# A change to a kernel

A Trainium2 kernel in raw Bass. Each change is traced through the code before it is run; then its result is given, and at the end why.

## The inputs

From the reference program:

~~~python
kernel_name = 'mk_gnn_ffn_d1_gnn_r8_29f4da'
_drawn_inputs = setup_inputs
def setup_inputs(seed: int=0):
    np.random.seed(seed)
    _w = jnp.asarray
    def _rec_inputs():
        import jax
        import jax.numpy as jnp
        _gk = jax.random.key(seed)
        x = -6.415e-05 + 1 * jax.random.normal(jax.random.fold_in(_gk, 1), (1250, 1024), jnp.float32)
        src = jax.random.randint(jax.random.fold_in(_gk, 2), (40000,), 0, 1250, jnp.int32)
        dst = jax.random.randint(jax.random.fold_in(_gk, 3), (40000,), 0, 1250, jnp.int32)
        _o = jnp.argsort(dst, stable=True)
        src = src[_o]
        dst = dst[_o]
        return (x, src, dst)
    x, src, dst = _rec_inputs()
    def _L0_gnn_setup():
        import jax, jax.numpy as jnp
        import numpy as np
        N_NODES = 1250
        N_EDGES = 20000
        DIM = 1024
        key = jax.random.key(seed)
        k1, k2, k3 = jax.random.split(key, 3)
        x = jax.random.normal(k1, (N_NODES, DIM), dtype=jnp.float32)
        edge_index = jax.random.randint(k2, (2, N_EDGES), 0, N_NODES, dtype=jnp.int64)
        W = jax.random.normal(k3, (DIM, DIM), dtype=jnp.float32) * (1.0 / np.sqrt(DIM))
        b = jnp.zeros((DIM,), dtype=jnp.float32)
        return {'x': x, 'edge_index': edge_index, 'W': W, 'b': b}
    _L0_gnn_all = _L0_gnn_setup()
    _L0_gnn_in = {k: v for k, v in _L0_gnn_all.items() if k in ('W', 'b')}
    del _L0_gnn_all
    def _L0_ffn_setup():
        import jax, jax.numpy as jnp
        import numpy as np
        B, N, DIM = (2, 256, 1024)
        HEADS, DIM_HEAD, EXPERTS = (8, 64, 8)
        SCALE = DIM_HEAD ** (-0.5)
        key = jax.random.key(seed)
        ks = jax.random.split(key, 6)
        dim_inner = HEADS * DIM_HEAD
        return {'x': jax.random.normal(ks[0], (B, N, DIM), jnp.float32), 'w_q': jax.random.normal(ks[1], (DIM, dim_inner), jnp.float32) * 0.02, 'w_k': jax.random.normal(ks[2], (DIM, dim_inner), jnp.float32) * 0.02, 'w_gate': jax.random.normal(ks[3], (DIM, HEADS * EXPERTS), jnp.float32) * 0.02, 'value_experts': jax.random.normal(ks[4], (EXPERTS, HEADS, DIM, DIM_HEAD), jnp.float32) * 0.02, 'output_experts': jax.random.normal(ks[5], (EXPERTS, HEADS, DIM_HEAD, DIM), jnp.float32) * 0.02}
    _L0_ffn_all = _L0_ffn_setup()
    _L0_ffn_in = {k: v for k, v in _L0_ffn_all.items() if k in ('w_q', 'w_k', 'w_gate', 'value_experts', 'output_experts')}
    del _L0_ffn_all
    return {'x': x, 'src': src, 'dst': dst, 'L0_gnn_W': _L0_gnn_in['W'], 'L0_gnn_b': _L0_gnn_in['b'], 'L0_ffn_w_q': _L0_ffn_in['w_q'], 'L0_ffn_w_k': _L0_ffn_in['w_k'], 'L0_ffn_w_gate': _L0_ffn_in['w_gate'], 'L0_ffn_value_experts': _L0_ffn_in['value_experts'], 'L0_ffn_output_experts': _L0_ffn_in['output_experts']}
def setup_inputs(seed=0):
    import zlib
    import numpy as np
    out = dict(_drawn_inputs(seed))
    spreads = {'L0_gnn_b': (0.0, 0.1)}
    factors = {'L0_ffn_w_q': 8.0,
     'L0_ffn_w_k': 8.0,
     'L0_ffn_w_gate': 4.557,
     'L0_ffn_value_experts': 4.481,
     'L0_ffn_output_experts': 4.522}
    for name, (base, spread) in spreads.items():
        noise = np.random.default_rng([zlib.crc32(name.encode()), seed]).standard_normal(out[name].shape)
        drawn = base * np.exp(spread * noise) if base else spread * noise
        out[name] = jnp.asarray(drawn.astype(out[name].dtype))
    for name, factor in factors.items():
        out[name] = (out[name] * factor).astype(out[name].dtype)
    return out
~~~

## The kernel

This version passes the check below. Parts that the changes do not touch are left out, as marked.

~~~python
from contextlib import ExitStack
import concourse.bass as bass
from concourse import mybir
F32 = mybir.dt.float32
F32R = mybir.dt.float32r
BF16 = mybir.dt.bfloat16
FP16 = mybir.dt.float16
I32 = mybir.dt.int32
U16 = mybir.dt.uint16
ALU = mybir.AluOpType
ACT = mybir.ActivationFunctionType
AX_X = mybir.AxisListType.X
P = 128
N = 1250
D = 1024
E = 40000
HEADS, DH, EXPERTS = 8, 64, 8
PAIRS = HEADS // 2
TILES = -(-N // P)
NP = TILES * P
QUADS = TILES // 2
LAST = N - (TILES - 1) * P
KT = D // P
HALF = 512
SCALE = DH ** -0.5
LN_EPS = 1e-5
NEG = -3.0e38
GROUP = 512
SUB = GROUP // P
GROUPS = -(-E // GROUP)
FULL_GROUPS = E // GROUP
REST = E - FULL_GROUPS * GROUP
BLOCK = 32
BLOCKS = NP // BLOCK
KEYS = BLOCK * TILES
BLOCK_KEY = 1024
OH_SLOTS = 2
PART = SUB // OH_SLOTS
POOL_SUBS = 1
M_SLOTS = 3
RING, RAW = 10, 4
SLOTS = {
# ... lines 43 to 46 left out
    "QK": [8, 9, 4, 5],
    "O0": [0, 1, 2, 3, 6, 7, 8, 9],
# ... lines 49 to 55 stand in the diff
    first, before, held, n = {}, {}, {}, 0
    for stage in stages:
        first[stage] = n
        for k, slot in enumerate(SLOTS[stage[0]]):
# ... lines 60 to 63 left out
CHUNK_FIRST, CHUNK_BEFORE = plan_chunks()
# ... lines 65 to 85 left out
def build(nc, x, src, dst, gnn_w, gnn_b, w_q, w_k, w_gate, value_experts, output_experts, out):
    with ExitStack() as ctx:
        def sem(name):
            return ctx.enter_context(nc.semaphore(name))
        base = (nc.sbuf_base + 63) // 64 * 64
        limit = nc.sbuf_usable_end
        def at(name, offset, shape, dtype):
            size = mybir.dt.size(dtype)
            for s in shape[1:]:
                size *= s
            assert base + offset + size <= limit, (name, base + offset + size, limit)
            return nc.alloc_sbuf_tensor_at(name, shape, dtype, offset=base + offset)
        class Region:
            def __init__(self, start):
                self.next = start
            def put(self, name, shape, dtype):
                t = at(name, self.next, shape, dtype)
                size = mybir.dt.size(dtype)
                for s in shape[1:]:
                    size *= s
# ... lines 106 to 115 stand in the diff
        ident_b = r.put("ident_b", [P, P], BF16)
        causal = r.put("causal", [P, 2, 2 * P], BF16)
        rank = r.put("rank", [P, EXPERTS], F32)
        ones = r.put("ones", [P, BLOCKS], F32)
        mv = r.put("mv", [P, TILES, 2], F32)
        rstd = r.put("rstd", [P, TILES], F32)
        nt = r.put("nt", [P, 4, TILES], F32)
        stats = r.put("stats", [P, 2, 6], F32)
        dinv = r.put("dinv", [P, TILES], F32)
# ... lines 125 to 131 stand in the diff
        a_at = r.next
        a_u16 = r.put("a_u16", [P, TILES, NP], U16)
        oh_at = r.next
        onehot = r.put("onehot", [P, OH_SLOTS, PART, P + KEYS], BF16)
# ... lines 136 to 139 left out
        srel = r.put("srel", [P, SUB], F32)
# ... lines 141 to 146 stand in the diff
        e_src = r.put("e_src", [GROUPS, GROUP], I32)
        e_t0 = r.put("e_t0", [GROUPS, GROUP], I32)
# ... lines 149 to 160 left out
        over_t = r.put("over_t", [BLOCKS, 2, GROUPS], F32)
        table_f = r.put("table_f", [BLOCKS, 3], F32)
# ... lines 163 to 177 stand in the diff
        kl_st = [r.put(f"kl_st{s}", [P, NP], F32R) for s in range(2)]
# ... lines 179 to 183 left out
        top = r.put("top", [P, TILES, HEADS * EXPERTS], F32)
        gate = r.put("gate", [P, TILES, HEADS], F32)
        shared_at = r.next
# ... lines 187 to 193 left out
        mask = r.put("mask", [P, 2, EXPERTS, P], BF16)
        q_lo_at = r.next
# ... lines 196 to 208 stand in the diff
        topT_dram = nc.dram_tensor("topT_dram", [HEADS * EXPERTS, NP], BF16).ap()
        consts = sem("consts")
        filled = sem("filled")
# ... lines 212 to 217 left out
        table_in = sem("table_in")
        raw_in = [sem(f"raw_in{i}") for i in range(RAW)]
# ... lines 220 to 226 stand in the diff
        ln_done = sem("ln_done")
        xT_pe = sem("xT_pe")
        xT_hi_done = sem("xT_hi_done")
        xT_lo_done = sem("xT_lo_done")
        h_pe = sem("h_pe")
        h_done = sem("h_done")
        key_ready = sem("key_ready")
        dst_ready = sem("dst_ready")
        held = sem("held")
        srel_ready = sem("srel_ready")
        src_ready = sem("src_ready")
# ... lines 238 to 256 stand in the diff
        topT_out = sem("topT_out")
# ... lines 258 to 262 left out
        qk_lo = sem("qk_lo")
# ... lines 264 to 267 left out
        neg_done = sem("neg_done")
        exp_done = sem("exp_done")
# ... lines 270 to 285 left out
        def cols(t, width=P):
            return slice(t * width, (t + 1) * width)
        def load_chunks(eng, stage, p, begin=0, end=KT):
# ... lines 289 to 315 left out
        def split_hi(act, stage, p, begin=0, end=KT):
            for k, place in list(enumerate(SLOTS[stage]))[begin:end]:
                slot, times = chunk_raw(stage, p, k)
                wait(act, raw_in[slot], times * 16)
                wait(act, chunk_used, chunk_before(stage, p, k))
                act.activation(ring_hi[:, place, :], raw[:, slot, :], ACT.Copy).then_inc(chunk_hi, 1)
        def split_lo(dve, stage, p, begin=0, end=KT):
            for k, place in list(enumerate(SLOTS[stage]))[begin:end]:
                slot, times = chunk_raw(stage, p, k)
                wait(dve, chunk_hi, chunk_number(stage, p, k) + 1)
                dve.tensor_tensor(ring_lo[:, place, :], raw[:, slot, :], ring_hi[:, place, :],
                                  ALU.subtract).then_inc(chunk_lo, 1)
# ... lines 328 to 333 left out
        def three(pe, acc_ap, w_hi, w_lo, m_hi_ap, m_lo_ap, start, stop):
            return [pe.matmul(acc_ap, w_hi, m_hi_ap, start=start, stop=False),
                    pe.matmul(acc_ap, w_hi, m_lo_ap, start=False, stop=False),
                    pe.matmul(acc_ap, w_lo, m_hi_ap, start=False, stop=stop)]
        @block.sync
        def _(sp):
            sp.wait_ge(filled, 3)
            for to, of in ((e_dst, dst), (e_dst_hi, dst), (e_src, src)):
# ... lines 342 to 367 stand in the diff
                sp.dma_start(x1_dram[cols(t), :], xres[:, t % 2, :]).then_inc(x1_out[t % 2], 16)
            for t in range(TILES):
# ... lines 370 to 376 stand in the diff
                    sp.wait_ge(filled, 5)
                    sp.dma_start(xres[0:LAST, t % 2, :], x[t * P:N, :]).then_inc(xres_in[t % 2], 16)
            store_x1(TILES - 2)
# ... lines 380 to 390 stand in the diff
                    sp.wait_ge(pv_pe, (2 * p) * 15)
                if m == 0 and not isinstance(p, int):
                    sp.wait_ge(q_in, 32 * p + 32)
                sp.wait_ge(x1_out[t % 2], (5 + (p - 1) * 10 + m // 2) * 16)
                rows = LAST if t == TILES - 1 else P
                sp.dma_start(acc[0:rows, t % 2, :], x1_dram[t * P:t * P + rows, cols(n, HALF)]).then_inc(acc_in[t % 2], 16)
# ... lines 397 to 401 left out
            def moe(p, to):
# ... lines 403 to 406 left out
                for m in range(2 * TILES):
# ... lines 408 to 411 left out
                    if not last and m == TILES:
                        load_chunks(sp, "VB", p, 0, RAW)
# ... lines 414 to 421 stand in the diff
                load_chunks(sp, "VA", p)
                load_chunks(sp, "QK", p)
                moe(p, x1_dram)
            moe(PAIRS, out)
            for i in range(2):
                sp.wait_ge(x1_out[i], (5 + PAIRS * 10) * 16)
# ... lines 428 to 492 left out
        def _(act):
            def sqrt_of(w, n):
                act.wait_ge(ln_var, n)
                act.activation(nt[:, 1, 0:w], nt[:, 0, 0:w], ACT.Sqrt).then_inc(ln_sqrt, 1)
            def xT_hi_part(t, n):
                act.wait_ge(xT_pe, n + 1)
                b = 2 * (n % 2)
                act.activation(xT_hi[:, :, cols(t)], bank[:, b:b + 2, :].rearrange("p b (k c) -> p (b k) c", c=P),
                               ACT.Copy).then_inc(xT_hi_done, 1)
            def h_part(n, t):
# ... lines 503 to 547 stand in the diff
                wait(act, pT_pe, 15 * g + (i // 2) * (i // 2 + 1) // 2)
                act.activation(prob[:, i % 2, 0:w], bank[:, 2:5, :].rearrange("p b c -> p (b c)")[:, 0:w], ACT.Exp,
                               bias=rowstat[:, 0, i % 2:i % 2 + 1], scale=SCALE,
                               accum_out=rowstat[:, 1, i % 2:i % 2 + 1]).then_inc(exp_done, 1)
            def pT_hi_parts(g, s, q):
# ... lines 553 to 559 stand in the diff
                    wait(act, pv_pe, n - 1)
                    act.activation(pT_hi[:, b, :], bank[:, 5 + b, :], ACT.Copy).then_inc(pT_hi_done, 1)
# ... lines 562 to 604 left out
            def moe(p, following=None):
# ... lines 606 to 609 left out
                split_hi(act, "O1", p, 2)
                for m in range(TILES + 2, 2 * TILES):
# ... lines 612 to 621 stand in the diff
                attention(2 * p - 1, 1, ("QK", p))
# ... lines 623 to 635 left out
            split_hi(act, "O0", PAIRS)
# ... lines 637 to 652 stand in the diff
                    last = three(pe, acc_ap, xT_hi[:, k, cols(t)], xT_lo[:, k, cols(t)],
# ... lines 654 to 660 stand in the diff
                    return
                g, s, q = ready
# ... lines 663 to 698 left out
            pe.wait_ge(table_ready, 2)
# ... lines 700 to 774 stand in the diff
                if stage == "VB" and t < 2:
                    pe.wait_ge(acc_done, 20 * p + 19 + t)
                dense(stage, p, t, bank[:, t % 2, :], values_pe, ready)
# ... lines 778 to 795 left out
            def values_and_attention(gv, stage, p, ga, sa):
                for t in range(TILES):
                    if ga is not None:
                        sim_row(ga, sa, t)
# ... lines 800 to 805 stand in the diff
                    else:
                        wait(pe, pT_lo_done, 30 * p)
                        wait(pe, o_done, 10 * p)
                    for j in range(2):
                        place = SLOTS["QK"][2 * m + j]
                        pe.wait_ge(chunk_lo, chunk_number("QK", p, 2 * m + j) + 1)
# ... lines 812 to 820 left out
            def moe(p):
                pe.wait_ge(picked_done, 2 * TILES * PAIRS if isinstance(p, int) else 20 * p + 10)
                for n in range(2):
                    stage = f"O{n}"
                    for t in range(TILES):
                        m = 20 * p + TILES * n + t
                        pe.wait_ge(acc_done, m - 1)
                        for e in range(EXPERTS):
# ... lines 829 to 838 left out
                            if t == TILES - 1 and e == 4:
                                of_three[0].then_inc(chunk_used, 1)
                            if e % 4 == 3:
                                last.then_inc(m_used, 1)
                            elif t == TILES - 1:
# ... lines 844 to 851 stand in the diff
                qk(p, (2 * p - 1, 1, QUADS - 1))
# ... lines 853 to 862 left out
        def _(dve):
# ... lines 864 to 919 left out
            def ln_chain(ins):
                ln[0] += 1
# ... lines 922 to 935 stand in the diff
                ln[0] += 2
# ... lines 937 to 963 stand in the diff
                with dve.Fori(0, count) as i:
                    g = (first + i).with_bounds(min_val=0, max_val=GROUPS - 1)
                    dve.wait_ge(dst_ready, OH_SLOTS * (past + i) + 1)
                    dve.tensor_scalar(krel[:, :], keyT[:, bass.ds(g, 1), :].rearrange("p a s -> p (a s)"),
                                      key_offset[:, b:b + 1], None, ALU.add).then_inc(key_ready, 1)
                    for slot in range(OH_SLOTS):
                        dve.wait_ge(onehot_used, OH_SLOTS * (past + i) + slot + 1)
# ... lines 971 to 973 left out
                        dve.wait_ge(key_ready, past + i + 1)
                        for s in range(PART):
# ... lines 976 to 1007 stand in the diff
                b = 2 * (t % 2)
                dve.scalar_tensor_tensor(out=y[:, :], in0=bank[:, b:b + 2, :].rearrange("p b c -> p (b c)"),
                                         scalar=dinv[:, t:t + 1], in1=bias[:, :], op0=ALU.mult,
                                         op1=ALU.add).then_inc(agg_read, 1)
                dve.wait_ge(agg_read, t + 1)
                dve.wait_ge(xres_in[t % 2], 16 * (t // 2 + 1))
                dve.scalar_tensor_tensor(out=tile, in0=y[:, :], scalar=0.0, in1=tile, op0=ALU.max,
# ... lines 1015 to 1025 stand in the diff
            of_max = gate[:, :, :].rearrange("p t h -> p (t h)").unsqueeze(2).broadcast_to(flat)
# ... lines 1027 to 1029 left out
            chain(dve.tensor_tensor(g_t[:, :, :], g_all[:, :, :], of_max, ALU.is_equal), gate_step)
# ... lines 1031 to 1038 stand in the diff
                    dve.wait_ge(chunk_used, chunk_number("VA", p + 1, 0))
# ... lines 1040 to 1044 left out
                dve.tensor_tensor(mul, bank[:, t % 2, :].rearrange("p (e c) -> p e c", e=EXPERTS), hot,
                                  ALU.mult).then_inc(picked_done, 1)
# ... lines 1047 to 1117 left out
            def qk_lo_parts(p, m):
                for s in range(2):
                    part = slice(s * DH, (s + 1) * DH)
                    dve.wait_ge(qk_hi, 4 * p + 2 * m + s + 1)
                    hi, lo = ((q_st[s], q_lo), (kh_st[s], kl_st[s]))[m]
                    b = 2 + 3 * m
                    dve.tensor_tensor(lo[part, :], bank[part, b:b + 3, :].rearrange("p b c -> p (b c)")[:, 0:NP],
                                      hi[part, :], ALU.subtract).then_inc(qk_lo, 1)
            def moe_half(p, half, following=None):
# ... lines 1127 to 1147 left out
                for t in range(TILES):
# ... lines 1149 to 1155 left out
                    if t == TILES - 2 and following:
                        split_lo(dve, *following, 0, 2)
# ... lines 1158 to 1169 stand in the diff
                split_lo(dve, "VA", p)
# ... lines 1171 to 1207 left out
~~~

## The check

Each version is built for the chip and then run in the instruction-level simulator with its race detector on. The run must end, and the outputs must be finite and agree with the reference within bounds. A version can fail by a data race, a semaphore race, a deadlock, NaN or inf, wrong values, a read of memory that it has not written, or a refusal by the build. The simulator fills memory that was never written with NaN and refuses most reads of bytes that still belong to an earlier tile.

## Change 1, to the kernel above

~~~diff
--- before.py
+++ after.py
@@ -49,7 +49,7 @@
     "O1": [4, 5, 0, 1, 2, 3, 6, 7],
     "VB": [8, 9, 0, 1, 2, 3, 6, 7],
 }
-FIRST = [("W0", 0), ("W1", 0), ("G", 0), ("VA", 0), ("QK", 0), ("VB", 0)]
+FIRST = [("W0", 0), ("W1", 0), ("G", 0), ("QK", 0), ("VA", 0), ("VB", 0)]
 EACH = ["VA", "QK", "O0", "O1", "VB"]
 def plan_chunks():
     stages = FIRST + [(s, p) for p in range(1, PAIRS) for s in EACH] + [("O0", PAIRS), ("O1", PAIRS)]
@@ -106,10 +106,11 @@
                 self.next += -(-size // 32) * 32
                 return t
         r = Region(0)
-        wide_at = 0
         xT_hi = r.put("xT_hi", [P, KT, NP], F32R)
         xT_lo = r.put("xT_lo", [P, KT, NP], F32R)
+        ring_hi_at = r.next
         ring_hi = r.put("ring_hi", [P, RING, HALF], F32R)
+        ring_lo_at = r.next
         ring_lo = r.put("ring_lo", [P, RING, HALF], F32R)
         raw = r.put("raw", [P, RAW, HALF], F32)
         ident = r.put("ident", [P, P], F32)
@@ -125,7 +126,19 @@
         rowstat = r.put("rowstat", [P, 4, 2], F32)
         scratch = r.put("scratch", [P, 8], F32)
         z = r.next
-        a_f = at("a_f", wide_at, [P, TILES, NP], F32)
+        h_hi = at("h_hi", 0, [P, TILES, D], F32R)
+        h_lo = at("h_lo", 4 * TILES * D, [P, TILES, D], F32R)
+        xin_place = (RING - 2) * HALF * 4
+        xin = [at("xin0", ring_hi_at + xin_place, [P, D], F32), at("xin1", ring_lo_at + xin_place, [P, D], F32)]
+        r = Region(ring_hi_at)
+        a_hi = r.put("a_hi", [P, 2, TILES, P], F32R)
+        a_lo = r.put("a_lo", [P, 2, TILES, P], F32R)
+        assert r.next <= ring_lo_at
+        a_sum_f = at("a_sum_f", ring_lo_at, [P, NP], F32)
+        r = Region(ring_lo_at)
+        xres = r.put("xres", [P, 2, D], F32)
+        y = r.put("y", [P, D], F32)
+        bias = r.put("bias", [P, D], F32)
         r = Region(z)
         h_at = z
         h = r.put("h", [P, TILES, D], F32)
@@ -141,6 +154,7 @@
         zeros_b = r.put("zeros_b", [P, KEYS], BF16)
         key_offset = r.put("key_offset", [P, BLOCKS], F32)
         table_row = r.put("table_row", [1, BLOCKS * 3], I32)
+        a_sum = r.put("a_sum", [P, NP], U16)
         r = Region(h_at)
         e_dst = r.put("e_dst", [GROUPS, GROUP], I32)
         e_dst_hi = r.put("e_dst_hi", [GROUPS, GROUP], I32)
@@ -163,15 +177,6 @@
         table_i = r.put("table_i", [BLOCKS, 3], I32)
         iota_f = r.put("iota_f", [P, KEYS], F32)
         assert r.next <= a_at
-        r = Region(a_at)
-        xin = r.put("xin", [P, 3, D], F32)
-        r = Region(a_at)
-        xres = r.put("xres", [P, 2, D], F32)
-        y = r.put("y", [P, D], F32)
-        bias = r.put("bias", [P, D], F32)
-        assert r.next <= oh_at
-        r = Region(oh_at)
-        a_sum = r.put("a_sum", [P, NP], F32)
         r = Region(z)
         q_st = [r.put(f"q_st{s}", [P, NP], F32R) for s in range(2)]
         kh_st = [r.put(f"kh_st{s}", [P, NP], F32R) for s in range(2)]
@@ -196,13 +201,13 @@
         acc = r.put("acc", [P, 2, HALF], F32)
         r = Region(q_lo_at)
         q_lo = r.put("q_lo", [P, NP], F32R)
-        r = Region(z)
-        x2in = r.put("x2in", [P, 3, D], F32)
+        r = Region(shared_at + 4 * 2 * HALF)
         logitT = r.put("logitT", [HEADS * EXPERTS, NP], F32)
         g_all = r.put("g_all", [P, TILES * HEADS, EXPERTS], F32)
         g_t = r.put("g_t", [P, TILES * HEADS, EXPERTS], F32)
         g_m = r.put("g_m", [P, TILES * HEADS], F32)
-        topT = r.put("topT", [HEADS * EXPERTS, NP], BF16)
+        assert r.next <= q_lo_at
+        topT = at("topT", shared_at + 4 * 2 * HALF, [HEADS * EXPERTS, NP], BF16)
         bank = ctx.enter_context(nc.psum_tensor("bank", [P, 8, HALF], F32))
         table_dram = nc.dram_tensor("table_dram", [BLOCKS * 3], I32).ap()
         x1_dram = nc.dram_tensor("x1_dram", [NP, D], F32).ap()
@@ -220,7 +225,7 @@
         chunk_hi = sem("chunk_hi")
         chunk_lo = sem("chunk_lo")
         chunk_used = sem("chunk_used")
-        xin_in = [sem(f"xin_in{i}") for i in range(3)]
+        xin_in = [sem(f"xin_in{i}") for i in range(2)]
         ln_step = sem("ln_step")
         ln_var = sem("ln_var")
         ln_sqrt = sem("ln_sqrt")
@@ -238,19 +243,21 @@
         onehot_used = sem("onehot_used")
         block_pe = sem("block_pe")
         block_done = sem("block_done")
-        a_ready = sem("a_ready")
-        a_diag = sem("a_diag")
-        a_step = sem("a_step")
+        a_loops = sem("a_loops")
         a_summed = sem("a_summed")
+        sum_ready = sem("sum_ready")
+        h_hi_done = sem("h_hi_done")
+        h_lo_done = sem("h_lo_done")
+        a_hi_done = sem("a_hi_done")
+        a_lo_done = sem("a_lo_done")
         deg_pe = sem("deg_pe")
-        h_scaled = sem("h_scaled")
+        dinv_done = sem("dinv_done")
         agg_pe = sem("agg_pe")
         agg_read = sem("agg_read")
         xres_in = [sem(f"xres_in{i}") for i in range(2)]
         bias_in = sem("bias_in")
         x1_ready = sem("x1_ready")
         x1_out = [sem(f"x1_out{i}") for i in range(2)]
-        x2_in = [sem(f"x2_in{i}") for i in range(3)]
         gate_pe = sem("gate_pe")
         gate_act = sem("gate_act")
         gate_step = sem("gate_step")
@@ -342,26 +349,27 @@
                 sp.dma_start(to[0:FULL_GROUPS, :], of[0:FULL_GROUPS * GROUP].rearrange("(g q) -> g q", q=GROUP)).then_inc(edges_in, 16)
                 sp.dma_start(to[FULL_GROUPS:GROUPS, 0:REST], of[FULL_GROUPS * GROUP:E].rearrange("(g q) -> g q", g=1)).then_inc(edges_in, 16)
             def load_x(t):
-                if t >= 3:
-                    sp.wait_ge(xT_pe, t - 2)
+                if t >= 2:
+                    sp.wait_ge(xT_pe, t - 1)
                 if t < TILES - 1:
-                    sp.dma_start(xin[:, t % 3, :], x[cols(t), :]).then_inc(xin_in[t % 3], 16)
+                    sp.dma_start(xin[t % 2][:, :], x[cols(t), :]).then_inc(xin_in[t % 2], 16)
                 else:
                     sp.wait_ge(filled, 4)
-                    sp.dma_start(xin[0:LAST, t % 3, :], x[t * P:N, :]).then_inc(xin_in[t % 3], 16)
-            for t in range(3):
+                    sp.dma_start(xin[t % 2][0:LAST, :], x[t * P:N, :]).then_inc(xin_in[t % 2], 16)
+            for t in range(2):
                 load_x(t)
             load_chunks(sp, "W0", 0)
             sp.wait_ge(table_done, 1)
             sp.dma_start(table_dram.rearrange("(b c) -> b c", c=3), table_i[:, :]).then_inc(table_out, 16)
             sp.wait_ge(table_out, 16)
             sp.dma_start(table_row[:, :], table_dram.rearrange("(a n) -> a n", a=1)).then_inc(table_in, 16)
-            for t in range(3, TILES):
+            for t in range(2, TILES):
                 load_x(t)
             load_chunks(sp, "W1", 0)
             load_chunks(sp, "G", 0)
-            sp.wait_ge(a_summed, 1)
-            sp.wait_ge(a_ready, TILES)
+            load_chunks(sp, "QK", 0, 0, 3)
+            sp.wait_ge(chunk_used, CHUNK_FIRST["G", 0])
+            sp.wait_ge(deg_pe, 1)
             sp.dma_start(bias[:, :], gnn_b.rearrange("(a n) -> a n", a=1).broadcast_to([P, D])).then_inc(bias_in, 16)
             def store_x1(t):
                 sp.wait_ge(x1_ready, t + 1)
@@ -370,7 +378,7 @@
                 if t >= 2:
                     store_x1(t - 2)
                     sp.wait_ge(x1_out[t % 2], 16 * (t // 2))
-                    sp.wait_ge(ln_var, TILES + t)
+                    sp.wait_ge(ln_done, TILES + t - 1)
                 if t < TILES - 1:
                     sp.dma_start(xres[:, t % 2, :], x[cols(t), :]).then_inc(xres_in[t % 2], 16)
                 else:
@@ -380,11 +388,6 @@
             store_x1(TILES - 1)
             for i in range(2):
                 sp.wait_ge(x1_out[i], 16 * TILES // 2)
-            sp.wait_ge(agg_pe, TILES)
-            for t in range(TILES):
-                if t >= 3:
-                    sp.wait_ge(xT_pe, TILES + t - 2)
-                sp.dma_start(x2in[:, t % 3, :], x1_dram[cols(t), :]).then_inc(x2_in[t % 3], 16)
             def sums_in(p, m):
                 t, n = m % TILES, m // TILES
                 if m == 0:
@@ -414,8 +417,8 @@
                     if not last and m == 2 * TILES - 1:
                         load_chunks(sp, "VB", p, RAW)
                     sums_out(p, m, to)
+            load_chunks(sp, "QK", 0, 3)
             load_chunks(sp, "VA", 0)
-            load_chunks(sp, "QK", 0)
             load_chunks(sp, "VB", 0)
             sp.wait_ge(topT_out, 16)
             with sp.Fori(1, PAIRS) as p:
@@ -503,45 +506,69 @@
                 u = n * TILES + t
                 wait_dense(act, h_pe, f"W{n}", 0, n, t)
                 act.activation(h[:, t, cols(n, HALF)], bank[:, 4 + u % 2, :], ACT.Copy).then_inc(h_done, 1)
+            def block_part(b):
+                act.wait_ge(block_pe, b + 1)
+                act.activation(a_u16[:, :, cols(b, BLOCK)],
+                               bank[:, 6 + b % 2, 0:KEYS].rearrange("p (d s) -> p s d", s=TILES),
+                               ACT.Copy).then_inc(block_done, 1)
+            def a_hi_part(t):
+                if t == 0:
+                    act.wait_ge(a_loops, TILES)
+                    act.wait_ge(chunk_used, CHUNK_FIRST["G", 0])
+                if t >= 2:
+                    act.wait_ge(agg_pe, t - 1)
+                act.activation(a_hi[:, t % 2, :, :], a_u16[:, :, cols(t)], ACT.Copy).then_inc(a_hi_done, 1)
             split_hi(act, "W0", 0)
+            for t in range(2):
+                sqrt_of(1, t + 1)
+            xT_hi_part(0, 0)
             act.wait_ge(table_done, 1)
             act.wait_ge(table_out, 16)
+            for u in range(2 * TILES):
+                n, t = u // TILES, u % TILES
+                if u + 1 < TILES:
+                    xT_hi_part(u + 1, u + 1)
+                if u == TILES - 1:
+                    act.wait_ge(xT_pe, TILES)
+                    split_hi(act, "W1", 0, 0, 2)
+                block_part(2 * u)
+                h_part(n, t)
+                if u == TILES - 1:
+                    split_hi(act, "W1", 0, 2)
+                if u + 2 < TILES:
+                    sqrt_of(1, u + 3)
+                block_part(2 * u + 1)
+            act.wait_ge(a_summed, TILES)
+            act.wait_ge(chunk_used, CHUNK_FIRST["G", 0])
+            act.activation(a_sum_f[:, :], a_sum[:, :], ACT.Copy).then_inc(sum_ready, 1)
+            a_hi_part(0)
+            sqrt_of(TILES, TILES + 1)
+            act.wait_ge(dinv_done, 1)
             for t in range(TILES):
-                sqrt_of(1, t + 1)
-                xT_hi_part(t, t)
-                if t >= 1:
-                    h_part(0, t - 1)
-            h_part(0, TILES - 1)
-            split_hi(act, "W1", 0)
-            for t in range(TILES):
-                h_part(1, t)
-                for b in range(t * BLOCKS // TILES, (t + 1) * BLOCKS // TILES):
-                    act.wait_ge(block_pe, b + 1)
-                    act.activation(a_u16[:, :, cols(b, BLOCK)],
-                                   bank[:, 6 + b % 2, 0:KEYS].rearrange("p (d s) -> p s d", s=TILES),
-                                   ACT.Copy).then_inc(block_done, 1)
-            act.wait_ge(block_done, BLOCKS)
-            for t in range(TILES):
-                act.activation(a_f[:, t, :], a_u16[:, t, :], ACT.Copy).then_inc(a_ready, 1)
-            sqrt_of(TILES, TILES + 1)
+                act.activation(h_hi[:, t, :], h[:, t, :], ACT.Copy, scale=dinv[:, t:t + 1]).then_inc(h_hi_done, 1)
+            a_hi_part(1)
             for t in range(TILES):
                 sqrt_of(1, TILES + 2 + t)
-            split_hi(act, "G", 0)
+                if t + 2 < TILES:
+                    a_hi_part(t + 2)
             for t in range(TILES):
                 xT_hi_part(t, TILES + t)
+            split_hi(act, "G", 0)
+            split_hi(act, "QK", 0, 0, 2)
             act.wait_ge(gate_pe, 1)
-            act.activation(logitT[:, :], bank[0:HEADS * EXPERTS, 2:5, :].rearrange("p b c -> p (b c)")[:, 0:NP],
+            act.activation(logitT[:, :], bank[0:HEADS * EXPERTS, 5:8, :].rearrange("p b c -> p (b c)")[:, 0:NP],
                            ACT.Copy).then_inc(gate_act, 1)
+            split_hi(act, "QK", 0, 2)
             act.wait_ge(gate_pe, 2)
             act.activation(g_all[:, :, :].rearrange("p a e -> p (a e)"),
-                           bank[:, 5:7, :].rearrange("p b c -> p (b c)")[:, 0:TILES * HEADS * EXPERTS],
+                           bank[:, 0:2, :].rearrange("p b c -> p (b c)")[:, 0:TILES * HEADS * EXPERTS],
                            ACT.Sigmoid).then_inc(gate_act, 1)
-            act.wait_ge(gate_pe, 3)
-            act.activation(topT[:, :], bank[0:HEADS * EXPERTS, 2:5, :].rearrange("p b c -> p (b c)")[:, 0:NP],
-                           ACT.Copy).then_inc(gate_act, 1)
-            act.wait_ge(gate_act, 3)
-            act.dma_start(topT_dram, topT[:, :]).then_inc(topT_out, 16)
-            split_hi(act, "VA", 0)
+            def topT_part():
+                act.wait_ge(gate_pe, 3)
+                act.activation(topT[:, :], bank[0:HEADS * EXPERTS, 2:5, :].rearrange("p b c -> p (b c)")[:, 0:NP],
+                               ACT.Copy).then_inc(gate_act, 1)
+                act.wait_ge(gate_act, 3)
+                act.dma_start(topT_dram, topT[:, :]).then_inc(topT_out, 16)
             def exps(g, i, w):
                 n = 10 * g + i
                 act.wait_ge(neg_done, n + 1)
@@ -553,7 +580,7 @@
                 for j in range(q + 1):
                     n = 15 * g + q * (q + 1) // 2 + j
                     b = (15 * s + q * (q + 1) // 2 + j) % 2
-                    if s == 0 and q == 0:
+                    if s == 0 and q == 0 and j == 0:
                         for i in range(2):
                             act.wait_ge(x1_out[i], (5 * g + 5) * 16)
                     act.wait_ge(pT_pe, n + 1)
@@ -612,10 +639,12 @@
                     masks_in(p, m)
                 if following:
                     split_hi(act, *following)
-            split_hi(act, "QK", 0)
             qk_hi_parts(0, 0)
+            split_hi(act, "VA", 0)
             qk_hi_parts(0, 1)
+            topT_part()
             split_hi(act, "VB", 0)
+            act.wait_ge(topT_out, 16)
             attention(0, 0)
             with act.Fori(1, PAIRS) as p:
                 split_hi(act, "VA", p)
@@ -637,16 +666,16 @@
             moe(PAIRS)
         @block.tensor
         def _(pe):
-            def transposes(n, tiles_in):
+            def transposes(n, tile_in):
                 pe.wait_ge(ln_done, n + 1)
                 if n >= 2:
                     pe.wait_ge(xT_lo_done, n - 1)
                 b = 2 * (n % 2)
                 for k in range(KT):
-                    last = pe.transpose(bank[:, b + k // 4, cols(k % 4)], tiles_in[:, (n % TILES) % 3, cols(k)], ident[:, :])
+                    last = pe.transpose(bank[:, b + k // 4, cols(k % 4)], tile_in[:, cols(k)], ident[:, :])
                 last.then_inc(xT_pe, 1)
-            def dense(stage, p, t, acc_ap, done, ready=None):
-                for k, place in enumerate(SLOTS[stage]):
+            def dense(stage, p, t, acc_ap, done, ready=None, begin=0, end=KT):
+                for k, place in list(enumerate(SLOTS[stage]))[begin:end]:
                     attend_step(ready, k)
                     if t == 0:
                         pe.wait_ge(chunk_lo, chunk_number(stage, p, k) + 1)
@@ -654,7 +683,7 @@
                                  ring_hi[:, place, :], ring_lo[:, place, :], k == 0, k == KT - 1)[-1]
                     if t == TILES - 1:
                         last.then_inc(chunk_used, 1)
-                if t < TILES - 1:
+                if t < TILES - 1 and end == KT:
                     last.then_inc(done, 1)
             def attend_step(ready, k):
                 if ready is None:
@@ -700,75 +729,75 @@
             pe.matmul(bank[0:BLOCKS, 7, 0:1], before_tri[0:BLOCKS, :], table_f[:, 1:2],
                       start=True, stop=True).then_inc(table_pe, 1)
             pe.wait_ge(table_done, 1)
-            def h_unit(n, t):
-                u = n * TILES + t
+            def count_block(b):
+                count = pe.value_load(table_row[0:1, 3 * b + 1:3 * b + 2], min_val=1, max_val=GROUPS)
+                past = pe.value_load(table_row[0:1, 3 * b + 2:3 * b + 3], min_val=0, max_val=GROUPS * BLOCKS)
+                counts = bank[:, 6 + b % 2, 0:KEYS]
+                if b >= 2:
+                    pe.wait_ge(block_done, b - 1)
+                free = dict(skip_group_check=True)
+                pe.matmul(counts, zeros_b[:, 0:P], zeros_b[:, :], start=True, stop=False, **free)
+                with pe.Fori(0, count) as i:
+                    for slot in range(OH_SLOTS):
+                        pe.wait_ge(dst_ready, OH_SLOTS * (past + i) + slot + 2)
+                        pe.wait_ge(src_ready, OH_SLOTS * (past + i) + slot + 2)
+                        for s in range(PART):
+                            last = pe.matmul(counts, onehot[:, slot, s, 0:P], onehot[:, slot, s, P:P + KEYS],
+                                             start=False, stop=False, **free)
+                        last.then_inc(onehot_used, 1)
+                pe.matmul(counts, zeros_b[:, 0:P], zeros_b[:, :], start=False, stop=True, **free).then_inc(block_pe, 1)
+            transposes(0, xin[0])
+            for u in range(2 * TILES):
+                n, t = u // TILES, u % TILES
+                if u + 1 < TILES:
+                    transposes(u + 1, xin[(u + 1) % 2])
                 pe.wait_ge(xT_lo_done, t + 1)
                 if u >= 2:
                     pe.wait_ge(h_done, u - 1)
-                dense(f"W{n}", 0, t, bank[:, 4 + u % 2, :], h_pe)
-            for t in range(TILES + 1):
-                if t < TILES:
-                    transposes(t, xin)
-                if t >= 1:
-                    h_unit(0, t - 1)
-            pe.wait_ge(table_in, 16)
+                for part in range(2):
+                    dense(f"W{n}", 0, t, bank[:, 4 + u % 2, :], h_pe, None, part * KT // 2, (part + 1) * KT // 2)
+                    if u == 0 and part == 0:
+                        pe.wait_ge(table_in, 16)
+                    count_block(2 * u + part)
+            pe.wait_ge(sum_ready, 1)
             for t in range(TILES):
-                h_unit(1, t)
-                for b in range(t * BLOCKS // TILES, (t + 1) * BLOCKS // TILES):
-                    count = pe.value_load(table_row[0:1, 3 * b + 1:3 * b + 2], min_val=1, max_val=GROUPS)
-                    past = pe.value_load(table_row[0:1, 3 * b + 2:3 * b + 3], min_val=0, max_val=GROUPS * BLOCKS)
-                    counts = bank[:, 6 + b % 2, 0:KEYS]
-                    if b >= 2:
-                        pe.wait_ge(block_done, b - 1)
-                    free = dict(skip_group_check=True)
-                    pe.matmul(counts, zeros_b[:, 0:P], zeros_b[:, :], start=True, stop=False, **free)
-                    with pe.Fori(0, count) as i:
-                        for slot in range(OH_SLOTS):
-                            pe.wait_ge(dst_ready, OH_SLOTS * (past + i) + slot + 2)
-                            pe.wait_ge(src_ready, OH_SLOTS * (past + i) + slot + 2)
-                            for s in range(PART):
-                                last = pe.matmul(counts, onehot[:, slot, s, 0:P], onehot[:, slot, s, P:P + KEYS],
-                                                 start=False, stop=False, **free)
-                            last.then_inc(onehot_used, 1)
-                    pe.matmul(counts, zeros_b[:, 0:P], zeros_b[:, :], start=False, stop=True, **free).then_inc(block_pe, 1)
-            pe.wait_ge(a_summed, 1)
-            for t in range(TILES):
-                last = pe.matmul(bank[:, 4, t:t + 1], a_sum[:, cols(t)], ones[:, 0:1], start=True, stop=True)
+                last = pe.matmul(bank[:, 4, t:t + 1], a_sum_f[:, cols(t)], ones[:, 0:1], start=True, stop=True)
             last.then_inc(deg_pe, 1)
-            pe.wait_ge(a_diag, TILES)
-            pe.wait_ge(h_scaled, TILES)
             for t in range(TILES):
                 if t >= 2:
                     pe.wait_ge(agg_read, t - 1)
+                pe.wait_ge(a_lo_done, t + 1)
                 for u in range(TILES):
+                    if t == 0:
+                        pe.wait_ge(h_lo_done, u + 1)
                     for n in range(2):
-                        last = pe.matmul(bank[:, 2 * (t % 2) + n, :], a_f[:, u, cols(t)], h[:, u, cols(n, HALF)],
-                                         start=(u == 0), stop=(u == TILES - 1))
+                        last = three(pe, bank[:, 2 * (t % 2) + n, :], a_hi[:, t % 2, u, :], a_lo[:, t % 2, u, :],
+                                     h_hi[:, u, cols(n, HALF)], h_lo[:, u, cols(n, HALF)], u == 0, u == TILES - 1)[-1]
                 last.then_inc(agg_pe, 1)
             pe.wait_ge(agg_read, TILES)
             for t in range(TILES):
-                transposes(TILES + t, x2in)
+                transposes(TILES + t, h[:, t, :])
             pe.wait_ge(xT_lo_done, 2 * TILES)
             pe.wait_ge(chunk_lo, chunk_number("G", 0, 0) + 1)
             GE = HEADS * EXPERTS
             place = SLOTS["G"][0]
             for k in range(KT):
                 for c, w in ((0, HALF), (HALF, HALF), (2 * HALF, NP - 2 * HALF)):
-                    last = three(pe, bank[0:GE, 2 + c // HALF, 0:w], ring_hi[:, place, cols(k, GE)],
+                    last = three(pe, bank[0:GE, 5 + c // HALF, 0:w], ring_hi[:, place, cols(k, GE)],
                                  ring_lo[:, place, cols(k, GE)], xT_hi[:, k, c:c + w], xT_lo[:, k, c:c + w],
                                  k == 0, k == KT - 1)[-1]
             last.then_inc(gate_pe, 1)
-            pe.wait_ge(gate_act, 1)
-            for t in range(TILES):
-                last = pe.transpose(bank[:, 5 + t // 8, cols(t % 8, GE)], logitT[:, cols(t)], ident[0:GE, 0:GE])
-                if t == 0:
-                    last.then_inc(chunk_used, 1)
-            last.then_inc(gate_pe, 1)
-            pe.wait_ge(gate_step, 5)
-            for t in range(TILES):
-                last = pe.transpose(bank[0:GE, 2 + t // 4, cols(t % 4)], top[:, t, :], ident[:, :])
-            last.then_inc(gate_pe, 1)
-            pe.wait_ge(gate_act, 3)
+            def gate_logits():
+                pe.wait_ge(gate_act, 1)
+                for t in range(TILES):
+                    last = pe.transpose(bank[:, t // 8, cols(t % 8, GE)], logitT[:, cols(t)], ident[0:GE, 0:GE])
+                last.then_inc(gate_pe, 1)
+            def top_transposes():
+                pe.wait_ge(gate_step, 5)
+                pe.wait_ge(qk_lo, 2)
+                for t in range(TILES):
+                    last = pe.transpose(bank[0:GE, 2 + t // 4, cols(t % 4)], top[:, t, :], ident[:, :])
+                last.then_inc(gate_pe, 1)
             def values_tile(g, stage, p, t, ready):
                 n = 10 * g + t
                 wait(pe, picked_done, n - 1)
@@ -800,6 +829,8 @@
                     values_tile(gv, stage, p, t, due(ga, sa, t) if ga is not None else None)
             def qk(p, ready=None):
                 for m in range(2):
+                    if isinstance(p, int) and m == 1:
+                        gate_logits()
                     b = 2 + 3 * m
                     if m == 0:
                         wait(pe, exp_done, 20 * p)
@@ -844,8 +875,14 @@
                                 last.then_inc(chunk_used, 1)
                         if t == TILES - 1:
                             pe.drain().then_inc(chunk_used, 1)
-            values_and_attention(0, "VA", 0, None, None)
+            pe.matmul(bank[0:1, 0, 0:1], ones[:, 0:1], ones[:, 0:1], start=True, stop=True).then_inc(chunk_used, 1)
             qk(0)
+            pe.wait_ge(gate_act, 2)
+            for t in range(TILES):
+                values_tile(0, "VA", 0, t, None)
+                if t == 1:
+                    top_transposes()
+            pe.wait_ge(gate_act, 3)
             values_and_attention(1, "VB", 0, 0, 0)
             with pe.Fori(1, PAIRS) as p:
                 values_and_attention(2 * p, "VA", p, 2 * p - 1, 1)
@@ -922,14 +959,19 @@
                 ins.then_inc(ln_step, 1)
                 dve.wait_ge(ln_step, ln[0])
             roots = [0]
-            def rsqrt(to, w):
+            def rsqrt(to, w, done=None):
                 roots[0] += 1
                 dve.wait_ge(ln_sqrt, roots[0])
                 ln_chain(dve.reciprocal(nt[:, 2, 0:w], nt[:, 1, 0:w]))
                 ln_chain(dve.tensor_tensor(nt[:, 3, 0:w], nt[:, 2, 0:w], nt[:, 2, 0:w], ALU.mult))
                 ln_chain(dve.tensor_tensor(nt[:, 3, 0:w], nt[:, 3, 0:w], nt[:, 0, 0:w], ALU.mult))
                 ln_chain(dve.tensor_scalar(nt[:, 3, 0:w], nt[:, 3, 0:w], -0.5, 1.5, ALU.mult, ALU.add))
-                ln_chain(dve.tensor_tensor(to, nt[:, 2, 0:w], nt[:, 3, 0:w], ALU.mult))
+                last = dve.tensor_tensor(to, nt[:, 2, 0:w], nt[:, 3, 0:w], ALU.mult)
+                if done is None:
+                    ln_chain(last)
+                else:
+                    last.then_inc(done, 1)
+                    dve.wait_ge(done, 1)
             def statistics(tile, t):
                 for n in range(2):
                     dve.bn_stats(stats[:, n, :], tile[:, cols(n, HALF)]).then_inc(ln_step, 1)
@@ -937,27 +979,22 @@
                 dve.wait_ge(ln_step, ln[0])
                 ln_chain(dve.bn_aggr(mv[:, t, :], stats[:, :, :]))
                 dve.tensor_scalar(nt[:, 0, 0:1], mv[:, t, 1:2], LN_EPS, None, ALU.add).then_inc(ln_var, 1)
+            def normalise(to, tile, t):
                 rsqrt(rstd[:, t:t + 1], 1)
-            def normalise(tile, t):
-                dve.tensor_scalar(tile, tile, mv[:, t, 0:1], rstd[:, t:t + 1], ALU.subtract, ALU.mult).then_inc(ln_done, 1)
+                dve.tensor_scalar(to, tile, mv[:, t, 0:1], rstd[:, t:t + 1], ALU.subtract, ALU.mult).then_inc(ln_done, 1)
             def xT_lo_part(t, n):
                 dve.wait_ge(xT_hi_done, n + 1)
                 b = 2 * (n % 2)
                 dve.tensor_tensor(xT_lo[:, :, cols(t)], bank[:, b:b + 2, :].rearrange("p b (k c) -> p (b k) c", c=P),
                                   xT_hi[:, :, cols(t)], ALU.subtract).then_inc(xT_lo_done, 1)
-            for t in range(TILES):
+            def x_statistics(t):
                 if t == TILES - 1:
-                    dve.wait_ge(xT_pe, TILES - 3)
-                    dve.memset(xin[96:P, t % 3, :], 0.0).then_inc(filled, 1)
+                    dve.wait_ge(xT_pe, TILES - 2)
+                    dve.memset(xin[t % 2][96:P, :], 0.0).then_inc(filled, 1)
                     dve.wait_ge(filled, 4)
-                dve.wait_ge(xin_in[t % 3], 16 * (t // 3 + 1))
-                tile = xin[:, t % 3, :]
-                statistics(tile, t)
-                normalise(tile, t)
-                xT_lo_part(t, t)
-            split_lo(dve, "W1", 0)
-            dve.wait_ge(table_in, 16)
-            for b in range(BLOCKS):
+                dve.wait_ge(xin_in[t % 2], 16 * (t // 2 + 1))
+                statistics(xin[t % 2], t)
+            def onehots(b):
                 first = dve.value_load(table_row[0:1, 3 * b:3 * b + 1], min_val=0, max_val=GROUPS - 1)
                 count = dve.value_load(table_row[0:1, 3 * b + 1:3 * b + 2], min_val=1, max_val=GROUPS)
                 past = dve.value_load(table_row[0:1, 3 * b + 2:3 * b + 3], min_val=0, max_val=GROUPS * BLOCKS)
@@ -976,32 +1013,54 @@
                             last = dve.tensor_scalar(onehot[:, slot, s, P:P + KEYS], iota[:, :],
                                                      krel[:, PART * slot + s:PART * slot + s + 1], None, ALU.is_equal)
                         last.then_inc(dst_ready, 1)
-            dve.wait_ge(block_done, BLOCKS)
-            dve.wait_ge(block_pe, BLOCKS)
-            sums = [0]
-            def a_chain(ins):
-                sums[0] += 1
-                ins.then_inc(a_step, 1)
-                dve.wait_ge(a_step, sums[0])
-            a_chain(dve.tensor_tensor(a_sum[:, :], a_u16[:, 0, :], a_u16[:, 1, :], ALU.add))
-            for u in range(2, TILES - 1):
-                a_chain(dve.tensor_tensor(a_sum[:, :], a_sum[:, :], a_u16[:, u, :], ALU.add))
-            dve.tensor_tensor(a_sum[:, :], a_sum[:, :], a_u16[:, TILES - 1, :], ALU.add).then_inc(a_summed, 1)
+            def sums_of(t):
+                dve.wait_ge(block_done, (t + 1) * P // BLOCK)
+                dve.tensor_tensor(a_u16[:, t, cols(t)], a_u16[:, t, cols(t)], ident[:, :], ALU.add).then_inc(a_loops, 1)
+                dve.wait_ge(a_loops, t + 1)
+                with nc.allow_low_precision("counts of at most 40001 are exact in 16 bits"):
+                    dve.tensor_reduce(a_sum[:, cols(t)], a_u16[:, :, cols(t)].rearrange("p u c -> p c u"), AX_X,
+                                      ALU.add).then_inc(a_summed, 1)
+            for t in range(2):
+                x_statistics(t)
+                normalise(xin[t][:, :], xin[t][:, :], t)
+            xT_lo_part(0, 0)
+            dve.wait_ge(table_in, 16)
+            for u in range(2 * TILES):
+                onehots(2 * u)
+                if u + 1 < TILES:
+                    xT_lo_part(u + 1, u + 1)
+                if u == TILES - 1:
+                    split_lo(dve, "W1", 0, 0, 2)
+                if u + 2 < TILES:
+                    x_statistics(u + 2)
+                onehots(2 * u + 1)
+                if u + 2 < TILES:
+                    normalise(xin[u % 2][:, :], xin[u % 2][:, :], u + 2)
+                if u == TILES - 1:
+                    split_lo(dve, "W1", 0, 2)
+                if u >= 2 and u % 2 == 0:
+                    sums_of(u // 2 - 1)
+            sums_of(TILES - 1)
+            dve.wait_ge(deg_pe, 1)
+            dve.tensor_copy(nt[:, 0, :], bank[:, 4, 0:TILES]).then_inc(ln_var, 1)
+            rsqrt(dinv[:, :], TILES, dinv_done)
+            def a_lo_part(t):
+                dve.wait_ge(a_hi_done, t + 1)
+                dve.tensor_tensor(a_lo[:, t % 2, :, :], a_u16[:, :, cols(t)], a_hi[:, t % 2, :, :],
+                                  ALU.subtract).then_inc(a_lo_done, 1)
+            a_lo_part(0)
             for t in range(TILES):
-                dve.wait_ge(a_ready, t + 1)
-                dve.tensor_tensor(a_f[:, t, cols(t)], a_f[:, t, cols(t)], ident[:, :], ALU.add).then_inc(a_diag, 1)
-            dve.wait_ge(deg_pe, 1)
-            dve.tensor_scalar(nt[:, 0, :], bank[:, 4, 0:TILES], 1.0, None, ALU.add).then_inc(ln_var, 1)
-            rsqrt(dinv[:, :], TILES)
-            dve.wait_ge(h_done, 2 * TILES)
-            for t in range(TILES):
-                dve.tensor_scalar(h[:, t, :], h[:, t, :], dinv[:, t:t + 1], None, ALU.mult).then_inc(h_scaled, 1)
-            dve.wait_ge(a_summed, 1)
+                dve.wait_ge(h_hi_done, t + 1)
+                dve.scalar_tensor_tensor(out=h_lo[:, t, :], in0=h[:, t, :], scalar=dinv[:, t:t + 1], in1=h_hi[:, t, :],
+                                         op0=ALU.mult, op1=ALU.subtract).then_inc(h_lo_done, 1)
+            a_lo_part(1)
+            dve.wait_ge(h_lo_done, TILES)
             dve.wait_ge(bias_in, 16)
             for t in range(TILES):
                 tile = xres[:, t % 2, :]
                 if t == TILES - 1:
                     dve.wait_ge(x1_out[t % 2], 16 * (t // 2))
+                    dve.wait_ge(ln_done, TILES + t)
                     dve.memset(xres[96:P, t % 2, :], 0.0).then_inc(filled, 1)
                     dve.wait_ge(filled, 5)
                 dve.wait_ge(agg_pe, t + 1)
@@ -1015,11 +1074,16 @@
                                          op1=ALU.add).then_inc(x1_ready, 1)
                 dve.wait_ge(x1_ready, t + 1)
                 statistics(tile, t)
+                normalise(h[:, t, :], tile, t)
+                if t + 2 < TILES:
+                    a_lo_part(t + 2)
+            for t in range(TILES):
+                xT_lo_part(t, TILES + t)
+            for i in range(2):
+                dve.wait_ge(x1_out[i], 16 * TILES // 2)
+            dve.wait_ge(ln_done, 2 * TILES)
             split_lo(dve, "G", 0)
-            for t in range(TILES):
-                dve.wait_ge(x2_in[t % 3], 16 * (t // 3 + 1))
-                normalise(x2in[:, t % 3, :], t)
-                xT_lo_part(t, TILES + t)
+            split_lo(dve, "QK", 0)
             steps[id(gate_step)] = 0
             dve.wait_ge(gate_act, 2)
             flat = [P, TILES * HEADS, EXPERTS]
@@ -1031,8 +1095,6 @@
             chain(dve.tensor_tensor(g_t[:, :, :], g_t[:, :, :], ranks, ALU.mult), gate_step)
             chain(dve.tensor_reduce(g_m[:, :], g_t[:, :, :], AX_X, ALU.max), gate_step)
             chain(dve.tensor_tensor(top_v, g_t[:, :, :], g_m[:, :].unsqueeze(2).broadcast_to(flat), ALU.is_equal), gate_step)
-            split_lo(dve, "VA", 0)
-            dve.wait_ge(topT_out, 16)
             def pick(g, t, stage, p):
                 n = 10 * g + t
                 if stage == "VB" and t == TILES - 1 and not isinstance(p, int):
@@ -1158,12 +1220,12 @@
                 if following:
                     split_lo(dve, *following, 2)
                 add(half * TILES + TILES - 1)
+            qk_lo_parts(0, 0)
+            split_lo(dve, "VA", 0)
+            qk_lo_parts(0, 1)
             for t in range(TILES):
                 pick(0, t, "VA", 0)
             finish_values(0, 0)
-            split_lo(dve, "QK", 0)
-            qk_lo_parts(0, 0)
-            qk_lo_parts(0, 1)
             split_lo(dve, "VB", 0)
             attention(0, 0, (1, "VB", 0))
             with dve.Fori(1, PAIRS) as p:
~~~

### Trace

1. Hunks in order.
   - `FIRST` puts QK before VA in round 0.
   - `a_f` is removed. `h_hi`, `h_lo` lie over `xT_hi`, `xT_lo`. `xin` has two tiles in ring slots 8 and 9. `a_hi`, `a_lo` lie in `ring_hi`; `a_sum_f`, `xres`, `y`, `bias` in `ring_lo`.
   - `a_sum` becomes U16. `x2in` goes. The gate buffers and `topT` move to `shared_at + 4096`.
   - Semaphores for loops, sums, hi and lo parts and dinv are added.
   - SP has two x slots, an early QK load and a `deg_pe` wait, and no x2 reload.
   - ACT and DVE interleave blocks, x tiles and W chunks.
   - PE counts two blocks per h unit and aggregates with `three`. The gate uses banks 5-7, then 0-1, then 2-4. QK runs before VA.

2. Bytes. `xT_hi` is 8\*1280\*4 = 40960 and `xT_lo` the same, so `ring_hi` is at 81920 and `ring_lo` at 102400. `h_hi` is 10\*1024\*4 = 40960, an exact cover; `h_lo` starts at 40960. `a_hi` plus `a_lo` is 2\*10240 = 20480, meeting `assert r.next <= ring_lo_at` with equality. `xres`, `y`, `bias` take 16384 bytes, and `xin1` starts at `ring_lo_at` + 16384, so they only touch. `a_sum` adds 2560 bytes after `table_row`. The limit and neighbouring allocations are left out, so that total cannot be formed. The gate buffers take 5120+2560+2560+320 = 10560 bytes, guarded by an assert whose operands are partly unseen.

3. x pipeline. Can `load_x(2)` overwrite tile 0? It waits `xT_pe` 1, which is tile 0 transposed. Tile 9 waits `xT_pe` 8 (tile 7 transposed) and `filled` 4; the DVE memset waits the same 8. `normalise(u+2)` comes after `onehots(2u+1)`, and its sqrt is issued before ACT's `block_part(2u+1)`. At u=0, PE runs `transposes(1)` with `ln_done` 2 already reached in the DVE prologue. At u=7, `x_statistics(9)` needs `xT_pe` 8, given at PE's u=6. `nt` is untouched between statistics and normalise. No cycle appears.

4. Counts interleaved with dense. PE at u issues half of `dense`, block 2u, the other half, then block 2u+1. ACT's `block_part(2u)` precedes `h_part`, matching `block_pe` then `h_pe`. Block b waits `block_done` b-1, freeing bank 6 + b%2. The open h group is in bank 4 or 5 and the counts in 6 or 7, so no `start` clears another group's bits.

5. W1 at u=9. ACT waits `xT_pe` 10, then splits W1 chunks 0 and 1. The later chunks can wait for W0's `chunk_used`, from PE at u=9, before any W1 read at u=10. DVE splits 0 and 1 before `onehots(19)` and the rest after. Block 19 waits only `block_done` 18, given by `block_part(17)`, so PE finishes it while ACT is still splitting. W0 and W1 slot lists are left out; xin's lifetime against them rests on unseen lines.

6. Degrees. `sums_of(0)` runs at u=2 and waits `block_done` 4, with blocks 0 to 5 already fed. `sums_of(8)` runs at u=18 (36), and the last waits 40. The identity is added before the reduce, guarded by `a_loops`, so removing `+ 1.0` from the degree is consistent. The reduce output in U16 is at most 40001, below 65536, and sits under `allow_low_precision`. The VectorE computes in fp32, exact there.

7. Is bank 4 free for `deg_pe`? PE waits `sum_ready`. ACT issues that after `a_summed` 10, which needs `block_done` 40, whose copy follows the last `h_part`. The Trainium skill's engine pages give ScalarE a strict FIFO queue, and engine-attached increments fire at completion. The same chain through DVE orders ACT's read of `h` for `h_hi` behind ACT's own writes, with a real semaphore between.

8. Does `h_hi` destroy xT still in use? ACT waits `chunk_used, CHUNK_FIRST["G", 0]` = 16, reached when W1's tile 9 has used all 8 chunks. DVE's `h_lo` follows `h_hi_done`. `a_sum_f` waits the same 16, and the bias and xres DMAs wait `deg_pe`, which ends its reads.

9. Aggregation. `a_hi_part(2)` waits `agg_pe` 1. PE tile 0 had waited `a_lo_done` 1, so DVE's read of that slot is over too. `a_lo_part(2)` follows `a_hi_done` 3. PE tile 1 needs only `a_lo_done` 2, given before the loop. ACT waits `ln_var` 12 at t=0: ten x tiles, the degree, then tile 0. The counts match through tile 9 (21).

10. xres reuse: SP waits `ln_done, TILES + t - 1`; at t=2 that is 11, tile 0 normalised, plus `x1_out` 16. DVE's tail memset waits `ln_done` 19 and `x1_out[1]` 64. `normalise` writes `h[:, t, :]` after `h_lo_done` 10, so both readers of h are done.

11. Back to xT. Transposes 10 to 19 follow `agg_read` 10 and all aggregation on PE. `xT_hi_part(0, 10)` waits `xT_pe` 11, so h_hi is dead. ACT splits G only after `xT_pe` 20. DVE's `split_lo` G waits both `x1_out` at 80 and `ln_done` 20, closing over xres.

12. Gate. Banks 5-7 are free: block and h copies preceded `sum_ready`. The dummy matmul supplies G's `chunk_used` = 17, replacing the removed increment; bank 0 is idle after `xT_lo_done` 20. QK chunk 3 reloads G's raw slot after DVE splits G; no circular wait. `gate_logits` waits `gate_act` 1 before QK m=1 writes 5-7, and writes banks 0 and 1 (8 and 2 tiles), as ACT reads them.

13. `top_transposes` waits `gate_step` 5 and `qk_lo` 2, so banks 2-4 have been read. It comes after values tile 1, which needs no pick beyond `picked_done` 0. DVE reaches pick 0 after `qk_lo_parts(0, 1)`, fed by ACT before `topT_part`. PE waits `gate_act` 2 before values take banks 0 and 1, and `gate_act` 3 before attention.

14. `topT` covers `logitT`'s first 2560 bytes; its readers ended at `gate_pe` 2. `g_all` starts 5120 bytes in, clear of it. ACT waits `topT_out` before attention. DVE's former wait is gone, so picks run during that DMA; their `mul` buffer is on left-out lines, and the 4096-byte offset leaves two [P, HALF] fp32 tiles.

15. Chunk order. Numbers are G 16, QK 17-20, VA 21-28, VB 29-36. Loads, both splits and PE uses follow that order. The body of `plan_chunks` is partly unseen.

16. Forecast. No printed line shows a fault. The riskiest new access is `h_hi` over `xT_hi`, closed by `act.wait_ge(chunk_used, CHUNK_FIRST["G", 0])`. Remaining risk lies in unseen slot lists, the space total and pick scratch. A pass is expected.

Verdict before the run: it passes the check (chance of passing: 80 in 100).

### Result

The version passed the check.

## Why change 1 passed

A near version failed with a data race:

~~~text
RaceCondition: Single-core race (core 0)
WRITE(prob_122) without proper synchronization with prior op READ(topT_134) that updates topT_out to 16, but this WRITE only waited on topT_out >= 0. The prior op is SDMA packets on HWDGE queue of Activation (qActDynamicHW) engines 0,1,2,3,4,5,6,7,8,9,10,11,12,13,14,15 (#0 on engine 0).
Prior Instruction I-3755 : ACT DMACopy wait:S[gate_act]>=3 out=[dt.bfloat16@topT_dram_set:[[1280, 64], [1, 1280]]] in=[dt.bfloat16@topT_134_set:[[1280, 64], [1, 1280]]] queue=qActDynamicHW mode=Copy oob_is_err=True cce_op=AluOpType.bypass single_packet=False ant_dge_precooked=False  update:S[topT_out]+=16
[cut]
~~~

From that version to this one:

~~~diff
--- before.py
+++ after.py
@@ -645,4 +645,5 @@
             topT_part()
             split_hi(act, "VB", 0)
+            act.wait_ge(topT_out, 16)
             attention(0, 0)
             with act.Fori(1, PAIRS) as p:
~~~

The place most likely to break was the reuse of `topT`'s bytes. The change places it at `shared_at + 4 * 2 * HALF`, issues its DMA to `topT_dram` from ACT in `topT_part()`, and removes DVE's `dve.wait_ge(topT_out, 16)`. In the kernel before, that DVE wait stood ahead of the picks and `attention`. ACT's `exps` waits for `neg_done` from DVE, so any write of `prob` came after the DMA had ended.

Here the line that keeps it right is `act.wait_ge(topT_out, 16)` before `attention(0, 0)`. The near version lacks only that line. Its message names WRITE(prob_122) against READ(topT_134) by the DMA of I-3755, with the write having "only waited on topT_out >= 0". The DMA's own `gate_act` wait orders its start, and SP's `topT_out` wait holds only SP.

The deciding rule is that a compute instruction may rewrite a DMA's source only once its engine knows that the DMA has completed, here by the full completion count. A place on the same issuing queue does not give that. The message shows the race. The Trainium skill's page on DMA says that only the full 16 means all data has landed, and that engines finish independently. The declaration of `prob` is left out; its overlap with `topT` comes from the message.

On a chip. No chip run of this version is shown, and a pass in the simulator leaves that open.

The trace in hindsight. The forecast was right. Step 14 decided it: it sees that "DVE's former wait is gone" and that "ACT waits `topT_out` before attention". It never names `prob` as the buffer over `topT`, and step 16 ranks `h_hi` over `xT_hi` as the riskiest access instead.

Recounted: gate buffers 5120+2560+2560+320 = 10560, `ln_var` 12 at tile 0 and 21 at tile 9, `x1_out` at 80, chunks G 16, QK 17-20, VA 21-28, VB 29-36.

Steps 2, 5, 14 and 15 rest partly on left-out lines: the space limit, the W0 and W1 slots, the `mul` buffer and `plan_chunks`. The pass settles these doubts for the build and simulator only.

To carry over. When a change moves a DMA's source buffer or drops a wait on that DMA's completion, list every later writer of those bytes, and check that each is still ordered after the full count, including writers on the engine that issued the DMA.
